# A change to a kernel

A Trainium2 kernel in raw Bass. Each change is traced through the code before it is run; then its result is given, and at the end why.

## The inputs

The reference program's inputs, by name, type and shape:

~~~text
L0_attn_X: float32 [2, 1024, 128]
L0_attn_W_qkv: float32 [128, 3072]
L0_attn_W_out: float32 [1024, 128]
L0_ffn_norm_weight: float32 [128]
L0_ffn_router_w: float32 [8, 128]
L0_ffn_sw1: float32 [128, 512]
L0_ffn_sb1: float32 [512]
L0_ffn_sw2: float32 [512, 128]
L0_ffn_sb2: float32 [128]
L0_ffn_ew1: float32 [8, 128, 512]
L0_ffn_eb1: float32 [8, 512]
L0_ffn_ew2: float32 [8, 512, 128]
L0_ffn_eb2: float32 [8, 128]
L1_attn_Wq: float32 [2048, 128]
L1_attn_Wk: float32 [2048, 128]
L1_attn_Wv: float32 [2048, 128]
L1_attn_Wo: float32 [128, 2048]
L1_attn_lambda_q1: float32 [8, 128]
L1_attn_lambda_k1: float32 [8, 128]
L1_attn_lambda_q2: float32 [8, 128]
L1_attn_lambda_k2: float32 [8, 128]
L1_attn_rms_scale: float32 [256]
L1_ffn_w1_w: float32 [512, 128]
L1_ffn_w1_s: float32 [512]
L1_ffn_w2_w: float32 [512, 128]
L1_ffn_w2_s: float32 [512]
L1_ffn_h1_w: float32 [512, 512]
L1_ffn_h1_s: float32 [512]
L1_ffn_h2_w: float32 [512, 512]
L1_ffn_h2_s: float32 [512]
L1_ffn_w3_w: float32 [128, 512]
L1_ffn_w3_s: float32 [128]
~~~

## The kernel

This version passes the check below. Parts that the changes do not touch are left out, as marked.

~~~python
import math
from contextlib import ExitStack
import concourse.bass as bass
from concourse import mybir
F32 = mybir.dt.float32
F32R = mybir.dt.float32r
ALU = mybir.AluOpType
ACT = mybir.ActivationFunctionType
AX = mybir.AxisListType
P = 128
EPS_LN = 1e-5
EPS_RMS0 = 1e-8
EPS_TOPK = 1e-6
EPS_RMS1 = 1e-5
LAMBDA_INIT = 0.8 - 0.6 * math.exp(-0.3 * 1)
BANK = 512
def sandwich_kernel(nc, t, out):
    B, SEQ, D = t["x"].shape
# ... lines 19 to 22 left out
    KT = SEQ // P
    H0, DH0 = t["l0_wv"].shape[0], 64
    H1, DH1 = t["l1_w"].shape[0], 128
    DV1 = 2 * DH1
    NE = t["ffn0_w1"].shape[1]
    NR = NE - 1
    HID = t["ffn0_w1"].shape[2]
    HT = HID // P
    SLOTS = B * KT
    assert D == P and B == 2 and KT == 8 and SEQ == 2 * BANK and HT == 4
    ctx = ExitStack()
    with ctx:
        def sem(name):
            return ctx.enter_context(nc.semaphore(name))
        def sb_in(scope):
            return lambda name, shape, dt=F32: scope.enter_context(nc.sbuf_tensor(name, shape, dt))
        ps_s = ctx.enter_context(nc.psum_tensor("ps_s", [P, 2, 2, BANK], F32))
        ps_t = ctx.enter_context(nc.psum_tensor("ps_t", [P, 2, BANK], F32))
        ps_o = ctx.enter_context(nc.psum_tensor("ps_o", [P, BANK], F32))
        ps_m = ctx.enter_context(nc.psum_tensor("ps_m", [P, BANK], F32))
# ... lines 43 to 69 left out
        a0_v = [sb(f"a0_v{b}", [P, KT, 2 * DH0], F32R) for b in range(B)]
        a0_p = [sb(f"a0_p{i}", [P, SEQ]) for i in range(4)]
        a0_pth = [sb(f"a0_pth{i}", [P, KT, BANK], F32R) for i in range(2)]
        a0_ptl = [sb(f"a0_ptl{i}", [P, KT, BANK], F32R) for i in range(2)]
# ... lines 74 to 104 left out
        WC = 4 * DH1 + DV1
        a1_w_raw = [sb(f"a1_w_raw{b}", [P, WC]) for b in range(B)]
        a1_w_hi = [sb(f"a1_w_hi{b}", [P, WC], F32R) for b in range(B)]
# ... lines 108 to 110 left out
        a1_vh = [sb(f"a1_vh{b}", [P, KT, DV1], F32R) for b in range(B)]
        a1_vl = [sb(f"a1_vl{b}", [P, KT, DV1], F32R) for b in range(B)]
        a1_p = [[sb(f"a1_p{i}{m}", [P, SEQ]) for m in range(2)] for i in range(2)]
        a1_ath = sb("a1_ath", [P, KT, P], F32R)
        a1_atl = sb("a1_atl", [P, KT, P], F32R)
        a1_on = [sb(f"a1_on{i}", [P, DV1]) for i in range(2)]
        a1_ot = [sb(f"a1_ot{i}", [P, DV1]) for i in range(2)]
        a1_sq = sb("a1_sq", [P, DV1])
# ... lines 119 to 121 left out
        a1_neglam = sb("a1_neglam", [P, H1])
        a1_lam = sb("a1_lam", [P, 4, H1])
        a1_lprod = sb("a1_lprod", [P, 2, H1])
        a1_lexp = sb("a1_lexp", [P, 2, H1])
        a1_negmax = sb("a1_negmax", [P, 2, 2])
        a1_sum = sb("a1_sum", [P, 2, 2])
        a1_rsum = sb("a1_rsum", [P, 2, 2])
        a1_c = sb("a1_c", [P, 2])
        a1_ss = sb("a1_ss", [P, 2])
        a1_r = sb("a1_r", [P, 2])
# ... lines 132 to 144 left out
        f1_wh = f1_w[:, 2 * HID:2 * HID + 2 * HT * HID].rearrange("p (w k n) -> p w k n", w=2, k=HT)
        f1_w3 = f1_w[:, 2 * HID + 2 * HT * HID:].rearrange("p (k n) -> p k n", k=HT)
        x_dram = t["x"].rearrange("b (t p) d -> p (b t) d", p=P)
        out_dram = out.rearrange("b (t p) d -> p (b t) d", p=P)
        S = {name: ctx.enter_context(nc.semaphore(name)) for name in (
            "pool_step", "norm_var", "norm_rstd", "waited", "x_lo", "x_turned", "x_hi", "ident_ready", "xst_ready",
            "y_zero", "y0_used", "y0_turned", "x1_ready", "dve_step", "out_stored",
            "a0_out_added", "a0_split_lo", "a0_split_in", "a0_o_out", "a0_out_in", "a0_p_normed", "a0_pt_lo",
            "a0_turned", "a0_pv", "a0_w_lo", "a0_wv_loaded", "a0_exped", "a0_scores", "a0_wo_loaded",
            "a0_split_hi", "a0_pt_hi", "a0_negmaxed", "a0_rsummed", "a0_wqk_loaded", "a0_w_hi",
            "f0_comb_ready", "f0_combT_in", "f0_combT_ready", "f0_small_loaded", "f0_bias_in", "f0_nT_ready",
            "f0_logits", "f0_exped", "f0_w1_hi_ready", "f0_y_started", "f0_w1_lo_ready", "f0_w2_loaded",
            "f0_relued", "f0_up", "f0_added", "f0_down",
# ... lines 158 to 164 stand in the diff
        )}
        S["x_loaded"] = [ctx.enter_context(nc.semaphore(f"x_loaded{i}")) for i in range(NC)]
        S["f0_w1_loaded"] = [ctx.enter_context(nc.semaphore(f"f0_w1_loaded{i}")) for i in range(NE)]
        S["a1_w_loaded"] = [ctx.enter_context(nc.semaphore(f"a1_w_loaded{i}")) for i in range(B)]
        def from0(count):
            return max(count, 0) if isinstance(count, int) else count
        def row(ap, h):
            if isinstance(h, int):
                return ap[h]
            return ap[bass.ds(h, 1)].rearrange("a p n -> (a p) n")
        def heads(eng, count, body):
            body(0, True, False)
            with eng.Fori(1, count - 1) as h:
# ... lines 178 to 198 left out
        def norm_stats(dve, n, par, src):
# ... lines 200 to 203 left out
            dve.sem_inc(S["waited"], 1)
# ... lines 205 to 207 left out
        def norm_apply(dve, n, par, src, dst):
            dve.wait_ge(S["norm_rstd"], n + 1)
            for i in range(TPC):
                ins = dve.tensor_scalar(dst(i), src(i), mv[:, par, i, 0:1], rstd[:, par, i:i + 1],
                                        ALU.subtract, ALU.mult)
            return ins
        def pool_rsqrt(pool, dst, src, eps):
            pool.tensor_scalar(dst, src, eps, None, ALU.add).then_inc(S["pool_step"], 1)
            pool.wait_ge(S["pool_step"], pool_steps.next())
            pool.sem_inc(S["waited"], 1)
            return pool.tensor_tensor(dst, dst, minus_half[:, 0:dst.shape[-1]], ALU.pow)
        def norm_rstd(pool, n, par):
            pool.wait_ge(S["norm_var"], n + 1)
            pool.sem_inc(S["waited"], 1)
            pool_rsqrt(pool, rstd[:, par, :], mv[:, par, :, 1], EPS_LN).then_inc(S["norm_rstd"], 1)
        def norm_rstd_rms(pool, n, par):
# ... lines 224 to 227 left out
            pool.sem_inc(S["waited"], 1)
            pool.tensor_tensor(msq[:, :], r, r, ALU.mult).then_inc(S["pool_step"], 1)
            pool.wait_ge(S["pool_step"], pool_steps.next())
            pool.sem_inc(S["waited"], 1)
            pool.tensor_tensor(msq[:, :], msq[:, :], mv[:, par, :, 1], ALU.mult).then_inc(S["pool_step"], 1)
            pool.wait_ge(S["pool_step"], pool_steps.next())
            pool.sem_inc(S["waited"], 1)
            pool_rsqrt(pool, r_rms[:, :], msq[:, :], EPS_RMS0).then_inc(S["pool_step"], 1)
            pool.wait_ge(S["pool_step"], pool_steps.next())
            pool.sem_inc(S["waited"], 1)
            pool.tensor_tensor(r, r, r_rms[:, :], ALU.mult).then_inc(S["norm_rstd"], 1)
        def add_and_norm(dve, n, c, src, dst):
# ... lines 240 to 242 left out
            dve.sem_inc(S["waited"], 1)
            xc = X[:, bass.ds(c * TPC, TPC), :]
            dve.tensor_tensor(xc, xc, xhat[:, :, :], ALU.add).then_inc(S["dve_step"], 1)
            dve.wait_ge(S["dve_step"], dve_steps.next())
            dve.sem_inc(S["waited"], 1)
            x_tile = lambda i: X[:, bass.ds(c * TPC + i, 1), :]
            norm_stats(dve, n + 1, 1, x_tile)
            return norm_apply(dve, n + 1, 1, x_tile, dst)
        def tile(buf, i):
            return buf[:, bass.ds(i, 1), :]
# ... lines 253 to 255 left out
        def turn_pe(pe, k, c, src):
            pe.wait_ge(S["x_lo"], from0(k - 1))
# ... lines 258 to 260 left out
        def turn_act(act, k, c, scale=1.0):
            act.wait_ge(S["x_turned"], k + 1)
            act.activation(xT_hi[:, c * BANK:(c + 1) * BANK], ps_t[:, c % 2, :], ACT.Copy, scale=scale)\
# ... lines 264 to 278 left out
        def input_dve(dve):
            dve.memset(ones[:, :], 1.0)
            dve.memset(Y[:, :, :], 0.0).then_inc(S["y_zero"], 1)
            for c in range(NC):
# ... lines 283 to 285 left out
                dve.wait_ge(S["x_turned"], from0(c - 1))
# ... lines 287 to 291 left out
        def input_pool(pool):
            pool.memset(minus_half[:, :], -0.5).then_inc(S["pool_step"], 1)
            pool.wait_ge(S["pool_step"], pool_steps.next())
            pool.sem_inc(S["waited"], 1)
# ... lines 296 to 313 left out
        def a0_piece(s, first, last):
            piece = A0_PIECES[s]
            if (first and piece[0] == "out" and piece[1] < 0) or (last and s in A0_NEXT):
                return None
            return piece
# ... lines 319 to 323 left out
        def a0_bank_free(pe, h, s, first, last):
            z = s - 1
            while z >= 0 and a0_piece(z, first, last) is None:
                z -= 1
            if (z >= 0 and A0_PIECES[z][0] == "out") or (z < 0 and not first):
# ... lines 329 to 331 left out
        def a0_pe_split(pe, piece):
            kind, b, half = piece
# ... lines 334 to 347 left out
        def a0_pe_turn(pe, g, q):
            pe.wait_ge(S["a0_p_normed"], g + 1)
            for half in range(2):
                pe.wait_ge(S["a0_pt_lo"], from0(2 * g + (half - 1)))
# ... lines 352 to 355 left out
        def a0_pe_pv(pe, n, of_head, quarter):
# ... lines 357 to 360 left out
            for kt in range(2 * quarter, 2 * quarter + 2):
                pe.matmul(ps_o[:, :], a0_v[b][:, kt, :], a0_pth[par][:, kt, :], start=kt == 0, stop=False)
                ins = pe.matmul(ps_o[:, :], a0_v[b][:, kt, :], a0_ptl[par][:, kt, :], start=False, stop=kt == KT - 1)
            if quarter == 3:
                ins.then_inc(S["a0_pv"], 1)
        def a0_pe(pe):
            pe.wait_ge(S["x_lo"], NC)
            pe.wait_ge(S["a0_w_lo"], 1)
            for i, s in enumerate(A0_NEXT):
# ... lines 370 to 372 left out
            def body(h, first, last):
                for s in range(SLOTS):
                    g = h * SLOTS + s
                    b, q = s // KT, s % KT
                    if s in (0, KT):
                        pe.wait_ge(S["a0_split_lo"], a0_splits(h, s - 1, last))
                    pe.wait_ge(S["a0_exped"], from0(g - 1))
# ... lines 380 to 385 left out
                    piece = a0_piece(s, first, last)
                    if piece is not None:
                        a0_bank_free(pe, h, s, first, last)
                        if piece[0] == "out":
                            if s == 11:
                                pe.wait_ge(S["a0_wo_loaded"], h * 16 + 16)
                            a0_pe_out(pe, h * 4 + piece[1], piece[1] % 2)
                        else:
# ... lines 394 to 397 left out
                            a0_pe_split(pe, piece)
                    if not (first and s < 2):
                        a0_pe_turn(pe, g - 2, (s - 2) % SLOTS)
                    n, quarter = (s - 6) // 4, (s - 6) % 4
                    if not (first and n < 0):
# ... lines 403 to 417 left out
        def a0_act_split(act, count, piece):
            kind, b, half = piece
# ... lines 420 to 424 left out
            elif kind == "q":
                ins = act.activation(a0_q[b][:, cols], ps_m[:, :], ACT.Copy, scale=DH0 ** -0.5)
# ... lines 427 to 429 left out
        def a0_dve_split(dve, count, piece):
            kind, b, half = piece
# ... lines 432 to 437 left out
            elif kind == "q":
                low = a0_q[b][DH0:2 * DH0, cols]
                ins = dve.scalar_tensor_tensor(out=low, in0=ps_m[DH0:2 * DH0, :], scalar=DH0 ** -0.5, in1=low,
                                               op0=ALU.mult, op1=ALU.subtract)
# ... lines 442 to 446 left out
        def a0_act(act):
            for i, s in enumerate(A0_NEXT):
# ... lines 449 to 455 left out
            def o_out(n, par):
                act.wait_ge(S["a0_pv"], n + 1)
                act.wait_ge(S["a0_out_in"], from0(n - 1))
                act.activation(a0_o[par][:, :], ps_o[:, :], ACT.Copy).then_inc(S["a0_o_out"], 1)
            def body(h, first, last):
                for s in range(SLOTS):
                    g = h * SLOTS + s
                    if s % 4 == 2 and not (first and s < 10):
                        o_out(h * 4 + (s - 10) // 4, (s - 10) // 4 % 2)
                    piece = a0_piece(s, first, last)
                    if piece is not None and piece[0] != "out":
                        a0_act_split(act, a0_splits(h, s, last), piece)
                    if not (first and s < 2):
                        q = (s - 2) % SLOTS
                        if q % 4 == 0:
                            act.wait_ge(S["a0_pv"], from0(h * 4 + ((s - 2) // 4 - 1)))
                        pt_hi(g - 2, q)
                    act.wait_ge(S["a0_negmaxed"], g + 1)
                    act.wait_ge(S["a0_turned"], from0(2 * g - 6))
# ... lines 475 to 482 left out
        def a0_dve(dve):
            for i, s in enumerate(A0_NEXT):
# ... lines 485 to 491 left out
            def add_out(n, of_head):
                dve.wait_ge(S["a0_out_in"], n + 1)
                dve.wait_ge(S["a0_out_added"], n)
                y = Yflat[:, of_head * BANK:(of_head + 1) * BANK]
                dve.tensor_tensor(y, ps_m[:, :], y, ALU.add).then_inc(S["a0_out_added"], 1)
            def rsum(g, s):
                col = slice(s % 4, s % 4 + 1)
                dve.wait_ge(S["a0_exped"], g + 1)
                dve.wait_ge(S["a0_p_normed"], from0(g - 3))
                dve.reciprocal(a0_rsum[:, col], a0_sum[:, col]).then_inc(S["a0_rsummed"], 1)
            def body(h, first, last):
                for s in range(SLOTS):
# ... lines 504 to 507 left out
                    if not (first and s < 1):
                        rsum(g - 1, (s - 1) % SLOTS)
                    piece = a0_piece(s, first, last)
                    if piece is not None and piece[0] == "out":
                        add_out(h * 4 + piece[1], piece[1] % 4)
                    elif piece is not None:
                        a0_dve_split(dve, a0_splits(h, s, last), piece)
                    if not (first and s < 2):
# ... lines 516 to 521 left out
            add_out(n - 2, 2)
            add_out(n - 1, 3)
        def a0_pool(pool):
            def weights(h):
                pool.wait_ge(S["a0_wqk_loaded"], h * 16 + 16)
                pool.sem_inc(S["waited"], 1)
                pool.tensor_scalar(a0_wqk_hi[:, :], a0_wqk_raw[:, :], 1.0, 0.0, ALU.mult, ALU.add)\
# ... lines 529 to 533 left out
            def scale(g, s):
                pool.wait_ge(S["a0_rsummed"], g + 1)
                pool.sem_inc(S["waited"], 1)
                pool.tensor_scalar(a0_p[s % 4][:, :], a0_p[s % 4][:, :], a0_rsum[:, s % 4:s % 4 + 1], 1.0,
                                   ALU.mult, ALU.mult).then_inc(S["a0_p_normed"], 1)
            def body(h, first, last):
                for s in range(SLOTS):
# ... lines 541 to 544 left out
                    if not (first and s < 1):
                        scale(g - 1, (s - 1) % SLOTS)
            heads(pool, H0, body)
            scale(H0 * SLOTS - 1, SLOTS - 1)
# ... lines 549 to 551 left out
        def a0_sp(sp):
            def body(h, first, last):
# ... lines 554 to 562 left out
        def f0_pre_pe(pe):
            pe.wait_ge(S["a0_out_added"], 4 * H0)
            for c in range(NC):
                pe.wait_ge(S["y0_used"], c)
                for i in range(TPC):
                    ins = pe.transpose(ps_o[:, i * P:(i + 1) * P], Yflat[:, (c * TPC + i) * P:(c * TPC + i + 1) * P],
# ... lines 569 to 592 left out
        def f0_pre_act(act):
            act.wait_ge(S["f0_small_loaded"], 16 * 4)
            for c in range(NC):
                act.wait_ge(S["x_turned"], TURN_A0 + c + 1)
                act.wait_ge(S["f0_logits"], from0(c - 1))
                act.activation(f0_nT[c % 2][:, :], ps_t[:, c % 2, :], ACT.Copy, scale=f0_nw[:, 0:1])\
                    .then_inc(S["f0_nT_ready"], 1)
                turn_act(act, TURN_A0 + c, c, scale=f0_nw[:, 0:1])
            act.wait_ge(S["f0_logits"], NC)
            act.activation(f0_prob[:, :, :], ps_m[:, 0:NT * NR].rearrange("p (t e) -> p t e", e=NR), ACT.Exp,
                           scale=-1.0).then_inc(S["f0_exped"], 1)
# ... lines 604 to 610 left out
        def f0_pre_dve(dve):
# ... lines 612 to 615 left out
            dve.sem_inc(S["waited"], 1)
            for c in range(NC):
                dve.wait_ge(S["y0_turned"], c + 1)
                dve.wait_ge(S["x_turned"], from0(TURN_A0 + c - 1))
                n = NORM_A0 + 2 * c
                src = lambda i: bank_tile(ps_o, i)
# ... lines 622 to 626 left out
                dve.tensor_tensor(xc, xc, xhat[:, :, :], ALU.add).then_inc(S["dve_step"], 1)
                dve.wait_ge(S["dve_step"], dve_steps.next())
                dve.sem_inc(S["waited"], 1)
# ... lines 630 to 641 left out
            step(dve.tensor_scalar(f0_tmp[:, :, :], f0_prob[:, :, :], 1.0, None, ALU.add))
            step(dve.reciprocal(f0_prob[:, :, :], f0_tmp[:, :, :]))
            for k, p in ((0, f0_prob), (1, f0_left)):
                step(dve.tensor_reduce(f0_top[k][:, :], p[:, :, :], AX.X, ALU.max))
                step(dve.tensor_tensor(f0_tmp[:, :, :], p[:, :, :], over_e(f0_top[k]), ALU.is_equal))
                step(dve.tensor_tensor(f0_tmp2[:, :, :], f0_tmp[:, :, :], rank, ALU.mult))
                step(dve.tensor_reduce(f0_idx[:, :], f0_tmp2[:, :, :], AX.X, ALU.max))
                step(dve.tensor_tensor(f0_one[k][:, :, :], f0_tmp2[:, :, :], over_e(f0_idx), ALU.is_equal))
                if k == 0:
                    step(dve.scalar_tensor_tensor(out=f0_left[:, :, :], in0=f0_one[0][:, :, :], scalar=-4.0,
                                                  in1=f0_prob[:, :, :], op0=ALU.mult, op1=ALU.add))
            step(dve.tensor_tensor(f0_den[:, :], f0_top[0][:, :], f0_top[1][:, :], ALU.add))
            step(dve.tensor_scalar(f0_den[:, :], f0_den[:, :], EPS_TOPK, None, ALU.add))
            step(dve.reciprocal(f0_idx[:, :], f0_den[:, :]))
            for k in range(2):
                step(dve.tensor_tensor(f0_top[k][:, :], f0_top[k][:, :], f0_idx[:, :], ALU.mult))
                step(dve.tensor_tensor(f0_one[k][:, :, :], f0_one[k][:, :, :], over_e(f0_top[k]), ALU.mult))
            dve.memset(f0_comb[:, :, NR:NE], 1.0)
            dve.tensor_tensor(f0_comb[:, :, 0:NR], f0_one[0][:, :, :], f0_one[1][:, :, :], ALU.add)\
# ... lines 661 to 669 left out
        def f0_sp(sp):
            sp.wait_ge(S["a0_out_added"], 4 * H0)
            for dst, name in ((f0_rw, "ffn0_rw"), (f0_nw, "ffn0_nw"), (f0_b2, "ffn0_b2")):
                sp.dma_start(dst[:, :], t[name]).then_inc(S["f0_small_loaded"], 16)
# ... lines 674 to 677 left out
        def f0_pe(pe):
# ... lines 679 to 682 left out
            with pe.Fori(0, NC) as c:
                x = bass.ds(c * BANK, BANK)
                def up(e):
                    for ht in range(HT):
                        if e == 0:
                            pe.wait_ge(S["f0_relued"], c * (NE * HT))
                        else:
                            pe.wait_ge(S["f0_relued"], from0(c * (NE * HT) + (HT * e + ht - 3)))
# ... lines 691 to 696 left out
                def down(e):
                    pe.wait_ge(S["f0_relued"], c * (NE * HT) + HT * (e + 1))
                    pe.wait_ge(S["f0_added"], from0(c * NE + max(e - 1, 0)))
# ... lines 700 to 709 left out
        def f0_act(act):
            with act.Fori(0, NC) as c:
                for e in range(NE):
                    for ht in range(HT):
                        act.wait_ge(S["f0_up"], c * (NE * HT) + (HT * e + ht + 1))
                        if ht == 0:
                            act.wait_ge(S["f0_down"], from0(c * NE + max(e - 1, 0)))
                        act.activation(f0_h[e % 2][ht][:, :], ps_s[:, ht // 2, ht % 2, :], ACT.Relu,
                                       bias=f0_b1[:, e, ht:ht + 1]).then_inc(S["f0_relued"], 1)
        def f0_dve(dve):
            dve.wait_ge(S["f0_y_started"], 1)
            with dve.Fori(0, NC) as c:
                dve_steps.enter(c, 4)
                for e in range(NE):
                    dve.wait_ge(S["f0_down"], c * NE + (e + 1))
                    dve.wait_ge(S["f0_added"], c * NE + e)
                    for i in range(TPC):
                        y = Y[:, bass.ds(c * TPC + i, 1), :]
                        w = f0_comb[:, bass.ds(c * TPC + i, 1), e:e + 1].rearrange("p a b -> p (a b)")
                        ins = dve.scalar_tensor_tensor(out=y, in0=bank_tile(ps_t[:, e % 2, :], i), scalar=w, in1=y,
                                                       op0=ALU.mult, op1=ALU.add)
                    ins.then_inc(S["f0_added"], 1)
                dve.wait_ge(S["f0_added"], c * NE + NE)
                dve.sem_inc(S["waited"], 1)
                y_tile = lambda i: Y[:, bass.ds(c * TPC + i, 1), :]
# ... lines 735 to 745 left out
        A1_FIRST = [piece for slot in HALF_BODY for piece in slot]
        NP1 = len(A1_FIRST)
        def a1_pieces(s, last):
            if last and s >= KT:
                return []
            return [(kind, 1 if s < KT else 0, half) for kind, half in HALF_BODY[s % KT]]
        def a1_splits(h, s, last, of_slot=99):
            n = sum(len(a1_pieces(z, last)) for z in range(s)) + min(of_slot, len(a1_pieces(s, last)) if s >= 0 else 0)
            return h * (2 * NP1) + (NP1 + n)
        def a1_pe_piece(pe, piece):
            kind, b, half = piece
            if kind == V:
                w = slice(4 * DH1, 4 * DH1 + DV1)
                for j in range(2):
                    k0 = b * SEQ + (half * 2 + j) * P
                    dst = ps_m[:, j * DV1:(j + 1) * DV1]
                    pe.matmul(dst, xT_hi[:, k0:k0 + P], a1_w_hi[b][:, w], start=True, stop=False)
                    pe.matmul(dst, xT_hi[:, k0:k0 + P], a1_w_lo[b][:, w], start=False, stop=False)
                    ins = pe.matmul(dst, xT_lo[:, k0:k0 + P], a1_w_hi[b][:, w], start=False, stop=True)
            else:
                w = slice(kind * DH1, (kind + 1) * DH1)
                x = slice(b * SEQ + half * BANK, b * SEQ + (half + 1) * BANK)
                pe.matmul(ps_m[:, :], a1_w_hi[b][:, w], xT_hi[:, x], start=True, stop=False)
                pe.matmul(ps_m[:, :], a1_w_hi[b][:, w], xT_lo[:, x], start=False, stop=False)
                ins = pe.matmul(ps_m[:, :], a1_w_lo[b][:, w], xT_hi[:, x], start=False, stop=True)
            ins.then_inc(S["a1_split_in"], 1)
        def a1_piece_parts(piece):
            kind, b, half = piece
# ... lines 774 to 780 left out
        def a1_act_piece(act, count, piece):
            hi, lo, src, scale = a1_piece_parts(piece)
            act.wait_ge(S["a1_split_in"], count)
            act.activation(hi, src, ACT.Copy, scale=scale).then_inc(S["a1_split_hi"], 1)
        def a1_dve_piece(dve, count, piece):
            hi, lo, src, scale = a1_piece_parts(piece)
            dve.wait_ge(S["a1_split_hi"], count)
            if scale == 1.0:
                ins = dve.tensor_tensor(lo, src, hi, ALU.subtract)
            else:
                ins = dve.scalar_tensor_tensor(out=lo, in0=src, scalar=scale, in1=hi, op0=ALU.mult, op1=ALU.subtract)
            ins.then_inc(S["a1_split_lo"], 1)
        def a1_pe_scores(pe, g, b, q, m):
            pe.wait_ge(S["a1_exped"], from0(2 * g + (m - 1)))
            for half in range(2):
                k = slice(half * BANK, (half + 1) * BANK)
                qs = slice(q * P, (q + 1) * P)
                dst = ps_s[:, m, half, :]
                pe.matmul(dst, a1_hi[b][Q1 + m][:, qs], a1_hi[b][K1 + m][:, k], start=True, stop=False)
                pe.matmul(dst, a1_hi[b][Q1 + m][:, qs], a1_lo[b][K1 + m][:, k], start=False, stop=False)
                ins = pe.matmul(dst, a1_lo[b][Q1 + m][:, qs], a1_hi[b][K1 + m][:, k], start=False, stop=True)
            ins.then_inc(S["a1_scores"], 1)
        def a1_pe_turn(pe, g, par):
            pe.wait_ge(S["a1_combined"], g + 1)
            for half in range(2):
                pe.wait_ge(S["a1_pt_lo"], from0(2 * g + (half - 1)))
                for j in range(4):
# ... lines 808 to 823 stand in the diff
            for j in range(2):
                ins = pe.transpose(ps_m[:, j * P:(j + 1) * P], a1_on[par][:, j * P:(j + 1) * P], ident[:, :])
            ins.then_inc(S["a1_ot_in"], 1)
        def a1_pe_out(pe, g, par, b):
            pe.wait_ge(S["a1_ot_out"], g + 1)
            for j in range(2):
                ins = pe.matmul(ps_m[:, 2 * P:3 * P], a1_ot[par][:, j * P:(j + 1) * P], a1_wo[b][:, j, :],
                                start=j == 0, stop=j == 1)
            ins.then_inc(S["a1_out_in"], 1)
        def a1_pe(pe):
            pe.wait_ge(S["f0_added"], NC * NE)
            for c in range(NC):
# ... lines 836 to 838 left out
            pe.matmul(ps_o[:, 0:2 * H1], ones[:, :], a1_lprod[:, :, :], start=True, stop=True)\
                .then_inc(S["a1_lsum_in"], 1)
            pe.wait_ge(S["x_lo"], TURN_F0 + NC)
            pe.wait_ge(S["a1_w_lo"], 1)
            for i, (kind, half) in enumerate(A1_FIRST):
                pe.wait_ge(S["a1_split_lo"], i)
                a1_pe_piece(pe, (kind, 0, half))
            pe.wait_ge(S["a1_lexped"], 1)
            def body(h, first, last):
                for s in range(SLOTS):
                    g = h * SLOTS + s
                    b, q = s // KT, s % KT
# ... lines 851 to 884 stand in the diff
            for c in range(NC):
                turn_act(act, TURN_F0 + c, c)
            act.wait_ge(S["a1_lsum_in"], 1)
            act.activation(a1_lexp[:, :, :], ps_o[:, 0:2 * H1].rearrange("p (m h) -> p m h", m=2), ACT.Exp)\
                .then_inc(S["a1_lexped"], 1)
            for i, (kind, half) in enumerate(A1_FIRST):
                a1_act_piece(act, i + 1, (kind, 0, half))
            def at_hi(g):
                act.wait_ge(S["a1_pv"], g)
                for half in range(2):
                    act.wait_ge(S["a1_turned"], 2 * g + (half + 1))
                    act.activation(a1_ath[:, half * 4:half * 4 + 4, :],
                                   ps_t[:, half, :].rearrange("p (t c) -> p t c", c=P), ACT.Copy)\
                        .then_inc(S["a1_pt_hi"], 1)
            def ot_out(g, par):
                act.wait_ge(S["a1_ot_in"], g + 1)
                act.activation(a1_ot[par][:, :], ps_m[:, 0:2 * P], ACT.Copy).then_inc(S["a1_ot_out"], 1)
            def softmax(g, par, m):
# ... lines 903 to 933 stand in the diff
                turn_dve(dve, TURN_F0 + c, c, ps_t[:, c % 2, :])
            dve.wait_ge(S["x_turned"], TURN_F0 + NC)
            dve.memset(Y[:, :, :], 0.0)
            def step(ins):
                ins.then_inc(S["dve_step"], 1)
                dve.wait_ge(S["dve_step"], dve_steps.next())
            dve.wait_ge(S["a1_lam_loaded"], 16)
            lam = a1_lam[:, :, :].rearrange("p (m w) h -> p m w h", w=2)
            dve.tensor_tensor(a1_lprod[:, :, :], lam[:, :, 0, :], lam[:, :, 1, :], ALU.mult)\
                .then_inc(S["a1_lprod_ready"], 1)
            dve.wait_ge(S["a1_lexped"], 1)
            step(dve.tensor_tensor(a1_neglam[:, :], a1_lexp[:, 1, :], a1_lexp[:, 0, :], ALU.subtract))
            step(dve.tensor_scalar(a1_neglam[:, :], a1_neglam[:, :], -LAMBDA_INIT, None, ALU.add))
            for i, (kind, half) in enumerate(A1_FIRST):
                a1_dve_piece(dve, i + 1, (kind, 0, half))
            def negmax(g, par, m):
                dve.wait_ge(S["a1_scores"], 2 * g + (m + 1))
                dve.tensor_reduce(a1_negmax[:, par, m:m + 1], ps_s[:, m, :, :], AX.XY, ALU.max, negate=True)\
                    .then_inc(S["a1_negmaxed"], 1)
            def at_lo(g):
                for half in range(2):
                    dve.wait_ge(S["a1_pt_hi"], 2 * g + (half + 1))
                    tiles = slice(half * 4, half * 4 + 4)
                    dve.tensor_tensor(a1_atl[:, tiles, :], ps_t[:, half, :].rearrange("p (t c) -> p t c", c=P),
                                      a1_ath[:, tiles, :], ALU.subtract).then_inc(S["a1_pt_lo"], 1)
            def add_out(g, tok_tile):
                dve.wait_ge(S["a1_out_in"], g + 1)
                y = Y[:, tok_tile, :]
# ... lines 962 to 1002 stand in the diff
            add_out(g - 1, SLOTS - 1)
        def a1_pool(pool):
            def weights(count, h, b):
                pool.wait_ge(S["a1_w_loaded"][b], h * 16 + 16)
                pool.sem_inc(S["waited"], 1)
                pool.tensor_scalar(a1_w_hi[b][:, :], a1_w_raw[b][:, :], 1.0, 0.0, ALU.mult, ALU.add)\
                    .then_inc(S["a1_w_hi"], 1)
                pool.wait_ge(S["a1_w_hi"], count)
                pool.tensor_tensor(a1_w_lo[b][:, :], a1_w_raw[b][:, :], a1_w_hi[b][:, :], ALU.subtract)\
                    .then_inc(S["a1_w_lo"], 1)
            def out_weights(h, b):
                if b == 0:
                    pool.wait_ge(S["a1_wo_loaded"], h * 16 + 16)
                    pool.sem_inc(S["waited"], 1)
                for j in range(2):
                    ins = pool.tensor_scalar(a1_wo[b][:, j, :], a1_wo_raw[:, j, :], a1_rms[:, j:j + 1],
                                             1.0 - LAMBDA_INIT, ALU.mult, ALU.mult)
                ins.then_inc(S["a1_wo_scaled"], 1)
            weights(1, 0, 0)
# ... lines 1022 to 1046 stand in the diff
                        pool.wait_ge(S["a1_out_in"], h * SLOTS)
                        pool.sem_inc(S["waited"], 1)
                        out_weights(h, 1)
                    if s == KT + 1 and not last:
                        pool.wait_ge(S["a1_split_in"], a1_splits(h, KT - 1, last))
                        weights(2 * h + 4, h + 1, 1)
                    if s == KT + 3 and not last:
                        pool.wait_ge(S["a1_out_in"], h * SLOTS + KT)
# ... lines 1055 to 1060 stand in the diff
            for b in range(B):
                sp.dma_start(a1_w_raw[b][:, :], t["l1_w"][0]).then_inc(S["a1_w_loaded"][b], 16)
            sp.dma_start(a1_lam[:, :, :], t["l1_lam"]).then_inc(S["a1_lam_loaded"], 16)
            sp.dma_start(a1_rms[:, :], t["l1_rms"]).then_inc(S["a1_rms_loaded"], 16)
            wo_raw = a1_wo_raw[:, :, :].rearrange("p a b -> p (a b)")
            sp.dma_start(wo_raw, t["l1_wo"][0]).then_inc(S["a1_wo_loaded"], 16)
            def body(h, first, last):
                if last:
                    return
                for b in range(B):
                    sp.wait_ge(S["a1_w_lo"], 2 * h + (b + 1))
                    sp.dma_start(a1_w_raw[b][:, :], row(t["l1_w"], h + 1)).then_inc(S["a1_w_loaded"][b], 16)
                sp.wait_ge(S["a1_wo_scaled"], 2 * h + 2)
                sp.dma_start(wo_raw, row(t["l1_wo"], h + 1)).then_inc(S["a1_wo_loaded"], 16)
            heads(sp, H1, body)
        F1_ITEMS = 3 * HT
        def f1_pre_dve(dve):
            for c in range(NC):
                dve.wait_ge(S["x_turned"], from0(TURN_A1 + c - 1))
                y_tile = lambda i: tile(Y, c * TPC + i)
                if c == 0:
                    dve.wait_ge(S["a1_added"], H1 * SLOTS)
# ... lines 1083 to 1104 left out
        def f1_pe(pe):
            pe.wait_ge(S["f1_w_ready"], 1)
            pe.wait_ge(S["x_lo"], 4 * NC)
            with pe.Fori(0, NC) as c:
                x = bass.ds(c * BANK, BANK)
                for ht in range(HT):
                    for w in range(2):
                        if ht < 2:
                            pe.wait_ge(S["f1_gelued"], c * (2 * HT))
                        else:
                            pe.wait_ge((S["f1_silued"], S["f1_gated"])[w], from0(c * HT + (ht - 1)))
# ... lines 1116 to 1119 left out
                for layer in range(2):
                    for ot in range(HT):
# ... lines 1122 to 1126 left out
                        for kt in range(HT):
                            if ot == 0:
                                pe.wait_ge(S["f1_split"], c * F1_ITEMS + (HT * layer + kt + 1))
                            w = f1_wh[:, layer, kt, cols]
                            pe.matmul(f1_bank(ot), w, f1_hi[layer][kt][:, :], start=kt == 0, stop=False)
                            ins = pe.matmul(f1_bank(ot), w, f1_lo[layer][kt][:, :], start=False, stop=kt == HT - 1)
                        ins.then_inc(S["f1_hidden"], 1)
                pe.wait_ge(S["f1_y_out"], c)
                for kt in range(HT):
                    pe.wait_ge(S["f1_split"], c * F1_ITEMS + (2 * HT + kt + 1))
                    pe.matmul(ps_o[:, :], f1_w3[:, kt, :], f1_hi[0][kt][:, :], start=kt == 0, stop=False)
                    ins = pe.matmul(ps_o[:, :], f1_w3[:, kt, :], f1_lo[0][kt][:, :], start=False, stop=kt == HT - 1)
# ... lines 1139 to 1144 left out
        def f1_act(act):
            act.wait_ge(S["f1_s_loaded"], 16)
            with act.Fori(0, NC) as c:
                for ht in range(HT):
                    act.wait_ge(S["f1_pre"], c * (2 * HT) + (2 * ht + 1))
                    act.wait_ge(S["f1_gated"], from0(c * HT + max(ht - 1, 0)))
                    act.activation(f1_a[ht % 2][:, :], f1_bank(2 * ht), ACT.Silu, scale=f1_s[:, ht:ht + 1])\
                        .then_inc(S["f1_silued"], 1)
                for layer in range(2):
                    for ot in range(HT):
# ... lines 1155 to 1157 left out
                        act.wait_ge(S["f1_split"], from0(c * F1_ITEMS + (item - 1)))
                        act.activation(f1_f[item % 2][:, :], f1_bank(ot), ACT.Gelu, scale=f1_s[:, k:k + 1])\
# ... lines 1160 to 1162 left out
                act.activation(f1_y[0][:, :], ps_o[:, :], ACT.Copy, scale=f1_s[:, 4 * HT:4 * HT + 1])\
                    .then_inc(S["f1_y_out"], 1)
        def f1_dve(dve):
            with dve.Fori(0, NC) as c:
                dve_steps.enter(c, 2)
                for item in range(F1_ITEMS):
                    f = f1_f[item % 2][:, :]
                    if item < HT:
                        dve.wait_ge(S["f1_silued"], c * HT + (item + 1))
                        dve.wait_ge(S["f1_pre"], c * (2 * HT) + (2 * item + 2))
                        dve.scalar_tensor_tensor(out=f, in0=f1_bank(2 * item + 1), scalar=f1_s[:, HT + item:HT + item + 1],
                                                 in1=f1_a[item % 2][:, :], op0=ALU.mult, op1=ALU.mult)\
# ... lines 1175 to 1178 left out
                    layer, kt = item // HT % 2, item % HT
                    dve.tensor_copy(f1_hi[layer][kt][:, :], f).then_inc(S["f1_hi_ready"], 1)
                    dve.wait_ge(S["f1_hi_ready"], c * F1_ITEMS + (item + 1))
                    dve.tensor_tensor(f1_lo[layer][kt][:, :], f, f1_hi[layer][kt][:, :], ALU.subtract)\
                        .then_inc(S["f1_split"], 1)
                dve.wait_ge(S["f1_y_turned"], c + 1)
                dve.sem_inc(S["waited"], 1)
# ... lines 1186 to 1191 left out
                xc = X[:, bass.ds(c * TPC, TPC), :]
                dve.tensor_tensor(xc, xc, xhat[:, :, :], ALU.add).then_inc(S["dve_step"], 1)
                dve.wait_ge(S["dve_step"], dve_steps.next())
                dve.sem_inc(S["waited"], 1)
# ... lines 1196 to 1201 left out
        def f1_load_sp(sp):
            sp.wait_ge(S["a1_added"], H1 * SLOTS)
# ... lines 1204 to 1261 left out
def kernel(**inputs):
# ... lines 1263 to 1267 left out
    D, H0, DH0, H1, HID, E = 128, 16, 64, 8, 512, 8
# ... lines 1269 to 1274 left out
    by_head = lambda a: a.reshape(H1, 2 * D, D).transpose(0, 2, 1)
# ... lines 1276 to 1279 left out
    arrays = {
# ... lines 1281 to 1291 left out
        "l1_wo": w["L1_attn_Wo"].reshape(D, H1, 2, D).transpose(1, 3, 2, 0).reshape(H1, D, 2 * D),
# ... lines 1293 to 1305 left out
~~~

## The check

Each version is built for the chip and then run in the instruction-level simulator with its race detector on. The run must end, and the outputs must be finite and agree with the reference within bounds. A version can fail by a data race, a semaphore race, a deadlock, NaN or inf, wrong values, a read of memory that it has not written, or a refusal by the build. The simulator fills memory that was never written with NaN and refuses most reads of bytes that still belong to an earlier tile.

## Change 1, to the kernel above

~~~diff
--- before.py
+++ after.py
@@ -158,7 +158,7 @@
             "a1_split_in", "a1_split_hi", "a1_split_lo", "a1_exped", "a1_scores", "a1_combined", "a1_pt_lo",
             "a1_turned", "a1_o_normed", "a1_pv", "a1_added", "a1_ot_in", "a1_ot_out", "a1_out_in",
             "a1_lprod_ready", "a1_lsum_in", "a1_w_lo", "a1_lexped", "a1_wo_scaled", "a1_pt_hi", "a1_negmaxed",
-            "a1_squared", "a1_lam_loaded", "a1_p2_scaled", "a1_rsummed", "a1_c_ready", "a1_rms_ready", "a1_w_hi",
+            "a1_squared", "a1_lam_loaded", "a1_rsummed", "a1_c_ready", "a1_rms_ready", "a1_w_hi",
             "a1_wo_loaded", "a1_rms_loaded", "a1_rms_eps",
             "f1_loaded", "f1_w_ready", "f1_gelued", "f1_pre", "f1_split", "f1_hidden", "f1_y_out", "f1_down",
             "f1_y_used", "f1_y_turned", "f1_s_loaded", "f1_gated", "f1_silued", "f1_hi_ready",
@@ -808,16 +808,17 @@
                     k0 = (half * 4 + j) * P
                     ins = pe.transpose(ps_t[:, half, j * P:(j + 1) * P], a1_p[par][0][:, k0:k0 + P], ident[:, :])
                 ins.then_inc(S["a1_turned"], 1)
-        def a1_pe_pv(pe, g, b):
-            pe.wait_ge(S["a1_o_normed"], g)
-            for kt in range(KT):
-                if kt % 4 == 0:
-                    pe.wait_ge(S["a1_pt_lo"], 2 * g + (kt // 4 + 1))
-                dst = ps_o[:, 0:DV1]
+        def a1_pe_pv(pe, g, b, half):
+            if half == 0:
+                pe.wait_ge(S["a1_o_normed"], g)
+            pe.wait_ge(S["a1_pt_lo"], 2 * g + (half + 1))
+            dst = ps_o[:, 0:DV1]
+            for kt in range(4 * half, 4 * half + 4):
                 pe.matmul(dst, a1_ath[:, kt, :], a1_vh[b][:, kt, :], start=kt == 0, stop=False)
                 pe.matmul(dst, a1_ath[:, kt, :], a1_vl[b][:, kt, :], start=False, stop=False)
                 ins = pe.matmul(dst, a1_atl[:, kt, :], a1_vh[b][:, kt, :], start=False, stop=kt == KT - 1)
-            ins.then_inc(S["a1_pv"], 1)
+            if half == 1:
+                ins.then_inc(S["a1_pv"], 1)
         def a1_pe_turn_o(pe, g, par):
             pe.wait_ge(S["a1_o_normed"], g + 1)
             pe.wait_ge(S["a1_added"], g)
@@ -851,34 +852,41 @@
                     if s % KT == 0:
                         pe.wait_ge(S["a1_split_lo"], a1_splits(h, s - 1, last))
                     a1_pe_scores(pe, g, b, q, 0)
+                    if not (first and s < 3):
+                        pe.wait_ge(S["a1_split_lo"], a1_splits(h, s - 1, last))
+                        a1_pe_turn_o(pe, g - 3, (s - 3) % 2)
                     if not (first and s < 2):
-                        pe.wait_ge(S["a1_split_lo"], a1_splits(h, s - 1, last))
-                        a1_pe_turn_o(pe, g - 2, s % 2)
-                    if not (first and s < 1):
-                        a1_pe_turn(pe, g - 1, (s - 1) % 2)
+                        a1_pe_pv(pe, g - 2, ((s - 2) % SLOTS) // KT, 0)
+                    if not (first and s < 3):
+                        if s == 3 or s == KT + 3:
+                            pe.wait_ge(S["a1_wo_scaled"], 2 * h + (1 + b))
+                        a1_pe_out(pe, g - 3, (s - 3) % 2, ((s - 3) % SLOTS) // KT)
                     if not (first and s < 2):
-                        if s == 2 or s == KT + 2:
-                            pe.wait_ge(S["a1_wo_scaled"], 2 * h + (1 + b))
-                        a1_pe_out(pe, g - 2, s % 2, ((s - 2) % SLOTS) // KT)
-                    a1_pe_scores(pe, g, b, q, 1)
+                        a1_pe_pv(pe, g - 2, ((s - 2) % SLOTS) // KT, 1)
                     pieces = a1_pieces(s, last)
                     if s % KT == 0 and pieces:
                         pe.wait_ge(S["a1_w_lo"], 2 * h + (2 if s == 0 else 3))
                     if pieces:
-                        pe.wait_ge(S["a1_added"], from0(g - 1))
+                        pe.wait_ge(S["a1_added"], from0(g - 2))
                         pe.wait_ge(S["a1_split_lo"], a1_splits(h, s - 1, last))
                         a1_pe_piece(pe, pieces[0])
-                    if not (first and s < 1):
-                        a1_pe_pv(pe, g - 1, ((s - 1) % SLOTS) // KT)
+                    a1_pe_scores(pe, g, b, q, 1)
                     if len(pieces) > 1:
                         pe.wait_ge(S["a1_split_lo"], a1_splits(h, s, last, 1))
                         a1_pe_piece(pe, pieces[1])
+                    if not (first and s < 1):
+                        a1_pe_turn(pe, g - 1, (s - 1) % 2)
             heads(pe, H1, body)
             g = H1 * SLOTS
+            a1_pe_turn_o(pe, g - 3, 1)
+            a1_pe_pv(pe, g - 2, 1, 0)
+            a1_pe_out(pe, g - 3, 1, 1)
+            a1_pe_pv(pe, g - 2, 1, 1)
+            a1_pe_turn(pe, g - 1, 1)
             a1_pe_turn_o(pe, g - 2, 0)
-            a1_pe_turn(pe, g - 1, 1)
+            a1_pe_pv(pe, g - 1, 1, 0)
             a1_pe_out(pe, g - 2, 0, 1)
-            a1_pe_pv(pe, g - 1, 1)
+            a1_pe_pv(pe, g - 1, 1, 1)
             a1_pe_turn_o(pe, g - 1, 1)
             a1_pe_out(pe, g - 1, 1, 1)
         def a1_act(act):
@@ -903,31 +911,33 @@
                 act.wait_ge(S["a1_negmaxed"], 2 * g + (m + 1))
                 act.activation(a1_p[par][m][:, :], ps_s[:, m, :, :], ACT.Exp, bias=a1_negmax[:, par, m:m + 1],
                                accum_out=a1_sum[:, par, m:m + 1]).then_inc(S["a1_exped"], 1)
-            def mean_square(g, par):
+            def sum_square(g, par):
                 act.wait_ge(S["a1_pv"], g + 1)
-                act.activation(a1_sq[:, :], ps_o[:, 0:DV1], ACT.Square, scale=DV1 ** -0.5,
+                act.activation(a1_sq[:, :], ps_o[:, 0:DV1], ACT.Square, scale=a1_rsum[:, par, 0:1],
                                accum_out=a1_ss[:, par:par + 1]).then_inc(S["a1_squared"], 1)
             def body(h, first, last):
                 for s in range(SLOTS):
                     g = h * SLOTS + s
                     if not (first and s < 2):
-                        ot_out(g - 2, s % 2)
+                        at_hi(g - 2)
                     if not (first and s < 1):
-                        at_hi(g - 1)
+                        softmax(g - 1, (s - 1) % 2, 1)
+                    if not (first and s < 3):
+                        ot_out(g - 3, (s - 3) % 2)
                     softmax(g, s % 2, 0)
-                    softmax(g, s % 2, 1)
-                    pieces = a1_pieces(s, last)
-                    if pieces:
-                        a1_act_piece(act, a1_splits(h, s, last, 1), pieces[0])
-                    if not (first and s < 1):
-                        mean_square(g - 1, (s - 1) % 2)
-                    if len(pieces) > 1:
-                        a1_act_piece(act, a1_splits(h, s, last, 2), pieces[1])
+                    if not (first and s < 2):
+                        sum_square(g - 2, s % 2)
+                    for i, piece in enumerate(a1_pieces(s, last)):
+                        a1_act_piece(act, a1_splits(h, s, last, i + 1), piece)
             heads(act, H1, body)
             g = H1 * SLOTS
+            at_hi(g - 2)
+            softmax(g - 1, 1, 1)
+            ot_out(g - 3, 1)
+            sum_square(g - 2, 0)
+            at_hi(g - 1)
             ot_out(g - 2, 0)
-            at_hi(g - 1)
-            mean_square(g - 1, 1)
+            sum_square(g - 1, 1)
             ot_out(g - 1, 1)
         def a1_dve(dve):
             for c in range(NC):
@@ -962,41 +972,50 @@
                 dve.tensor_tensor(y, ps_m[:, 2 * P:3 * P], y, ALU.add).then_inc(S["a1_added"], 1)
             def factors(g, h, par):
                 dve.wait_ge(S["a1_exped"], 2 * g + 2)
-                dve.wait_ge(S["a1_p2_scaled"], from0(g - 1))
+                dve.wait_ge(S["a1_combined"], from0(g - 1))
                 dve.reciprocal(a1_rsum[:, par, :], a1_sum[:, par, :]).then_inc(S["a1_rsummed"], 1)
                 dve.wait_ge(S["a1_rsummed"], g + 1)
-                dve.tensor_tensor(a1_c[:, par:par + 1], a1_rsum[:, par, 1:2], a1_neglam[:, bass.ds(h, 1)], ALU.mult)\
-                    .then_inc(S["a1_c_ready"], 1)
+                dve.sem_inc(S["waited"], 1)
+                dve.scalar_tensor_tensor(out=a1_c[:, par:par + 1], in0=a1_rsum[:, par, 1:2],
+                                         scalar=a1_sum[:, par, 0:1], in1=a1_neglam[:, bass.ds(h, 1)],
+                                         op0=ALU.mult, op1=ALU.mult).then_inc(S["a1_c_ready"], 1)
             def combine(g, par):
-                dve.wait_ge(S["a1_p2_scaled"], g + 1)
+                dve.wait_ge(S["a1_c_ready"], g + 1)
                 p1, p2 = (a1_p[par][m][:, :] for m in range(2))
-                dve.scalar_tensor_tensor(out=p1, in0=p1, scalar=a1_rsum[:, par, 0:1], in1=p2,
+                dve.scalar_tensor_tensor(out=p1, in0=p2, scalar=a1_c[:, par:par + 1], in1=p1,
                                          op0=ALU.mult, op1=ALU.add).then_inc(S["a1_combined"], 1)
             def norm_o(g, par):
                 dve.wait_ge(S["a1_rms_ready"], g + 1)
                 dve.wait_ge(S["a1_ot_in"], from0(g - 1))
-                dve.tensor_scalar(a1_on[par][:, :], ps_o[:, 0:DV1], a1_r[:, par:par + 1], None, ALU.mult)\
-                    .then_inc(S["a1_o_normed"], 1)
+                dve.tensor_scalar(a1_on[par][:, :], ps_o[:, 0:DV1], a1_r[:, par:par + 1], a1_rsum[:, par, 0:1],
+                                  ALU.mult, ALU.mult).then_inc(S["a1_o_normed"], 1)
             def body(h, first, last):
                 for s in range(SLOTS):
                     g = h * SLOTS + s
+                    if not (first and s < 2):
+                        at_lo(g - 2)
                     negmax(g, s % 2, 0)
                     if not (first and s < 1):
-                        at_lo(g - 1)
-                    if not (first and s < 2):
-                        add_out(g - 2, (s - 2) % SLOTS)
-                    negmax(g, s % 2, 1)
+                        factors(g - 1, h if s else h - 1, (s - 1) % 2)
+                    if not (first and s < 3):
+                        add_out(g - 3, (s - 3) % SLOTS)
+                    if not (first and s < 1):
+                        combine(g - 1, (s - 1) % 2)
                     pieces = a1_pieces(s, last)
                     if pieces:
                         a1_dve_piece(dve, a1_splits(h, s, last, 1), pieces[0])
-                    factors(g, h, s % 2)
-                    if not (first and s < 1):
-                        norm_o(g - 1, (s - 1) % 2)
+                    negmax(g, s % 2, 1)
+                    if not (first and s < 2):
+                        norm_o(g - 2, s % 2)
                     if len(pieces) > 1:
                         a1_dve_piece(dve, a1_splits(h, s, last, 2), pieces[1])
-                    combine(g, s % 2)
             heads(dve, H1, body)
             g = H1 * SLOTS
+            at_lo(g - 2)
+            factors(g - 1, H1 - 1, 1)
+            combine(g - 1, 1)
+            add_out(g - 3, SLOTS - 3)
+            norm_o(g - 2, 0)
             at_lo(g - 1)
             add_out(g - 2, SLOTS - 2)
             norm_o(g - 1, 1)
@@ -1022,25 +1041,18 @@
             weights(2, 0, 1)
             pool.wait_ge(S["a1_rms_loaded"], 16)
             out_weights(0, 0)
-            def p2_scale(g, par):
-                pool.wait_ge(S["a1_c_ready"], g + 1)
-                pool.sem_inc(S["waited"], 1)
-                p2 = a1_p[par][1][:, :]
-                pool.tensor_scalar(p2, p2, a1_c[:, par:par + 1], 1.0, ALU.mult, ALU.mult)\
-                    .then_inc(S["a1_p2_scaled"], 1)
             def rms(g, par):
                 pool.wait_ge(S["a1_squared"], g + 1)
                 pool.sem_inc(S["waited"], 1)
                 r = a1_r[:, par:par + 1]
-                pool.tensor_scalar(r, a1_ss[:, par:par + 1], EPS_RMS1, None, ALU.add).then_inc(S["a1_rms_eps"], 1)
+                pool.tensor_scalar(r, a1_ss[:, par:par + 1], 1.0 / DV1, EPS_RMS1, ALU.mult, ALU.add).then_inc(S["a1_rms_eps"], 1)
                 pool.wait_ge(S["a1_rms_eps"], g + 1)
                 pool.tensor_tensor(r, r, minus_half[:, 0:1], ALU.pow).then_inc(S["a1_rms_ready"], 1)
             def body(h, first, last):
                 for s in range(SLOTS):
                     g = h * SLOTS + s
-                    if not (first and s < 1):
-                        rms(g - 1, (s - 1) % 2)
-                    p2_scale(g, s % 2)
+                    if not (first and s < 2):
+                        rms(g - 2, s % 2)
                     if s == 1 and not last:
                         weights(2 * h + 3, h + 1, 0)
                     if s == 3:
@@ -1055,6 +1067,7 @@
                         pool.sem_inc(S["waited"], 1)
                         out_weights(h + 1, 0)
             heads(pool, H1, body)
+            rms(H1 * SLOTS - 2, 0)
             rms(H1 * SLOTS - 1, 1)
         def a1_sp(sp):
             sp.wait_ge(S["x1_ready"], NC)
~~~

### Trace

1. Hunks in order.
 - Hunk 1: drops semaphore `a1_p2_scaled`.
 - Hunk 2: `a1_pe_pv` is split into halves (ps_o; waits `a1_o_normed`, `a1_pt_lo`).
 - Hunk 3: PE slot order and tail; turn_o/out move from g-2 to g-3, pv from g-1 to g-2, turn to slot end, scores m=1 after piece 0.
 - Hunk 4: ACT; `mean_square` becomes `sum_square` with scale `a1_rsum`, the order is new, and softmax m=1 runs a slot late.
 - Hunk 5: DVE; `factors`, `combine`, `norm_o` and the order change.
 - Hunk 6: Pool; `p2_scale` goes, rms takes `1.0 / DV1`, with lag 2.
 - Hunk 7: Pool tail gains `rms(H1 * SLOTS - 2, 0)`.

2. Algebra. c = rsum1·sum0·neglam and p = p2·c + p1, so rsum0·p = rsum0·p1 + rsum1·neglam·p2, the old combination. `sum_square` accumulates (rsum0·o)², Pool forms ss/DV1 + eps, and `norm_o` multiplies by r and rsum0. Values agree. The two pointer scalars of `norm_o` share fp32, as the Trainium skill's VectorE page requires, and only ps_o is a PSUM tensor input. The ACT scale is a [P,1] SBUF operand, which its ScalarE page allows.

3. Slot g in full, middle trip g = 20.
 PE: scores(20,0), turn_o(17), pv0(18), out(17), pv1(18), piece0, scores(20,1), piece1, turn(19).
 ACT: at_hi(18), softmax(19,1), ot_out(17), softmax(20,0), sum_square(18), pieces.
 DVE: at_lo(18), negmax(20,0), factors(19), add_out(17), combine(19), piece0, negmax(20,1), norm_o(18), piece1.
 Pool: rms(18).

4. Is there a wait cycle? scores(20,0) needs exped 39, reached by softmax(19,0) in slot 19. turn_o(17) needs o_normed 18, from norm_o(17) in slot 19. pv0(18) needs pt_lo 37: at_lo(18) follows at_hi(18), which needs turned 37 from the end of PE slot 19 and pv 18. out(17) needs ot_out 18, behind softmax(19,1), which needs negmaxed 40 from DVE slot 19. piece0 needs added 18: add_out(17) is behind factors(19), which needs exped 40 from that same softmax. scores(20,1) needs exped 40. turn(19) needs combined 20 and pt_lo 37, 38. sum_square(18) needs pv 19, produced before piece0. norm_o(18) needs rms_ready 19 and ot_in 17. Every edge points backward.

5. First trips. Slot 0: `from0(g - 2)` gives 0; ACT runs softmax(0,0) and pieces; DVE negmax(0,1) awaits scores(0,1), which needs exped 0. Slot 1: softmax(0,1) makes exped 2, factors(0) and combine(0) follow, and turn(0) gets combined 1. Slot 2: pv(0). Slot 3: turn_o(0), out(0), with wo_scaled 1. At slot 11, b=1 asks wo_scaled 2, supplied by Pool slot 3. No cycle.

6. Tail, g = 128. PE: turn_o(125), pv0(126), out(125), pv1(126), turn(127), turn_o(126), pv0(127), out(126), pv1(127), turn_o(127), out(127). ACT supplies at_hi(126), softmax(127,1), ot_out(125), sum_square(126), at_hi(127), ot_out(126), sum_square(127), ot_out(127). DVE supplies at_lo(126), factors and combine(127), add_out(125) to tile 13, norm_o(126), at_lo(127), add_out(126), norm_o(127), add_out(127). turn_o(127) needs added 127, from add_out(126). Pool runs rms(126), rms(127). The counts raised once a tile close at 128 each; exped, raised twice a tile, at 256.

7. ps_m is one bank for pieces, turn_o and out. Can a reader overlap a PE write? turn_o(17) waits split_lo of slot 19's pieces and added 17. out(17) waits ot_out 18, so ACT has left the bank. piece0 waits `from0(g - 2)` = 18, so add_out(17) has read it. piece1 waits for piece0's split_lo. The ACT and DVE piece reads are chained by `a1_split_hi`. Closed.

8. ps_o: pv0(18) waits o_normed 18, i.e. norm_o(17) has read. Half 1 continues with start false; the out between halves goes to ps_m, so its `first_mm` clears another bank's bits (the Trainium skill's PSUM page limits the clear to the addressed bank). sum_square waits pv, and norm_o waits rms_ready, which follows squared. Closed. ps_t: turn(19) half 0 waits pt_lo 37, half 1 waits 38. ps_s: scores(20,m) waits exped 39+m.

9. Is `a1_rsum` overwritten while ACT reads it? factors(19) writes par 1, last read by sum_square(17) and norm_o(17). norm_o(17) sits in DVE slot 19 and waited rms_ready 18, hence squared 18. ACT's new read in sum_square(18) follows factors(18) through rsummed, c_ready, combined 19, turn, at_lo and pv 19. The later norm_o read on DVE comes after its own rsummed wait. Closed.

10. `a1_sum[:, par, 0:1]` is newly read as a scalar by factors(19), after exped 40. Its next writer softmax(21,0) waits negmaxed 43, and negmax(21,0) follows combine(19), which waited c_ready 20. `a1_c` is read after that same wait: the explicit self-wait covers the same-engine read-after-write warned of on the VectorE page. `a1_negmax` par m is rewritten by negmax(20,m) after factors(18) waited exped 38.

11. `a1_p`: softmax(20,0) writes p[0][0], last read by turn(18). ACT's at_hi(18) waited turned 38. p[0][1] is read by combine(18), and softmax(20,1) waits negmaxed 42, later on DVE. `a1_ath`: at_hi(18) waits pv 18. `a1_on`: norm_o(18) waits ot_in 17, so turn_o(16) is done. `a1_r`: rms(18) follows pv 19, hence o_normed 18. `a1_ot`: ot_out(17) waits ot_in 18, behind out(15) on PE. All ordered.

12. Head index: `factors(g - 1, h if s else h - 1, ...)`. At s=0 of head 1 the tile is 15 of head 0, column 0; the tail uses H1-1. For `first`, s≥1, so -1 is never formed. Output weights: Pool slot 3 rewrites wo[1] after out_in h·16, whose last out is in PE slot 2. Slot 11 rewrites wo[0] after out_in h·16+8, whose out is in slot 10. Neither blocks.

13. V buffers. pv of tile 7 moves from slot 8 to slot 9, while slot 8's pieces write batch 0 of the next head. ACT's piece waits only `a1_split_in`. If HALF_BODY's first slot held V, `a1_vh[0]` would be overwritten before pv(7). Formerly piece 0 there preceded pv and piece 1 followed it. V in slot 9 or later is safe, since pv1 precedes piece0. HALF_BODY stands in left-out lines 735 to 745, so this stays an open exposure without a printed fault. Q and K pieces always write the other batch than the slot's scores, also with m=1 moved.

14. Removed waits: p2_scaled was awaited only by factors and combine, and both now use combined and c_ready. No printed line still names it. Pool no longer touches `a1_p`.

15. Weighing: every printed dependency closes, and the algebra holds. The riskiest new access is ACT's and DVE's late read of `a1_rsum`, closed by `dve.wait_ge(S["a1_rms_ready"], g + 1)` ahead of the next factors on that parity. The remaining doubt is the unseen place of V in HALF_BODY. The forecast is a pass.

Verdict before the run: it passes the check (chance of passing: 80 in 100).

### Result

The version failed with a data race.

~~~text
RaceCondition: Single-core race (core 0)
WRITE(a1_w_hi0) without proper synchronization with prior op READ(a1_w_hi0) which is PE instruction #5923, but this WRITE is only synchronized with PE instructions through #5904.
Prior Instruction I-5097 :  PE Matmult out=[dt.float32@ps_m_set:[[512, 128], [1, 512]]] in=[dt.float32r@xT_lo_set:[[2048, 128], [1, 512]], dt.float32r@a1_w_hi0_set+256:[[768, 128], [1, 128]]] start_tensor_calc=False stop_tensor_calc=False tile_size=(128, 128) tile_position=(0, 0) 
Current Instruction I-11223 :  PL TensorScalarPtr out=[dt.float32r@a1_w_hi0_set:[[768, 128], [1, 768]]] in=[dt.float32@a1_w_raw0_set:[[768, 128], [1, 768]], 1, 0] op0=AluOpType.mult reverse0=False op1=AluOpType.add reverse1=False apply_transpose=False is_tensor_scalar_addr=False is_scalar_tensor_tensor=False is_tensor_tensor_scan=False negate_second_output=False  update:S[a1_w_hi]++1
~~~

## Trying a fix

Pool's `tensor_scalar` in `weights` overwrites `a1_w_hi0` while PE instruction #5923 may still read it; Pool is ordered only behind PE through #5904. That matmul reads columns 256 to 383 with `xT_lo`, a batch 0 piece of `a1_pe_piece`. At head 0, slot 1, `weights(3, 1, 0)` waits for its DMA only. Formerly `rms(g - 1)` ran first: `a1_squared` 1 needed `a1_pv` 1, behind every `A1_FIRST` piece on PE. With `if not (first and s < 2)` around `rms(g - 2)`, head 0 has no rms by slot 1, and the `p2_scale` waits are gone too. In later heads `rms(g - 2)` still covers slot 15. Pool must wait for the buffer's readers: `a1_split_in` at `a1_splits(h, -1, last)`, as slot `KT + 1` does for batch 1; `a1_wo` has its `a1_out_in` waits.

~~~diff
--- before.py
+++ after.py
@@ -1055,4 +1055,5 @@
                         rms(g - 2, s % 2)
                     if s == 1 and not last:
+                        pool.wait_ge(S["a1_split_in"], a1_splits(h, -1, last))
                         weights(2 * h + 3, h + 1, 0)
                     if s == 3:
~~~

The count is h * 2 * NP1 + NP1: all `A1_FIRST` pieces for head 0, and all pieces through slot 15 of the head before otherwise. PE issues them before slot 1 and needs this `weights` only at slot 8, so no cycle appears. PE's later increments follow the counted ones. The doubt left is step 13: a V piece in the first slot of `HALF_BODY` would overwrite `a1_vh[0]` before the later pv. That place is unseen but seems unlikely. Chance of passing: 85 in 100.

The patched version failed with a data race.

~~~text
RaceCondition: Single-core race (core 0)
WRITE(a1_rsum) without proper synchronization with prior op READ(a1_rsum) which is DVE instruction #1760, but this WRITE is only synchronized with DVE instructions through #1759.
Prior Instruction I-1546 : DVE TensorScalarPtr wait:S[a1_ot_in]>=0 out=[dt.float32@a1_on0_set:[[256, 128], [1, 256]]] in=[dt.float32@ps_o_set:[[512, 128], [1, 256]], dt.float32@a1_r_set:[[2, 128], [1, 1]], dt.float32@a1_rsum_set:[[4, 128], [1, 1]]] op0=AluOpType.mult reverse0=False op1=AluOpType.mult reverse1=False apply_transpose=False is_tensor_scalar_addr=False is_scalar_tensor_tensor=False is_tensor_tensor_scan=False negate_second_output=False  update:S[a1_o_normed]++1
Current Instruction I-1557 : DVE Reciprocal wait:S[a1_combined]>=1 out=[dt.float32@a1_rsum_set:[[4, 128], [1, 2]]] in=[dt.float32@a1_sum_set:[[4, 128], [1, 2]]]  update:S[a1_rsummed]++1
~~~

### A second try, on top of the first

The first fault is gone, and a second one that it hid now shows. The reciprocal of `factors(2)`, which waits `a1_combined` for 1, overwrites `a1_rsum` of parity 0 while DVE instruction #1760, `norm_o(0)` writing `a1_on0`, may still read it as its second scalar. DVE is ordered behind itself only through #1759: by the code, `negmax(2, 1)`, which stands just before `norm_o(0)` and reaches `factors(2)` through `softmax(2, 1)` and the `a1_exped` wait. The change's new scalar `a1_rsum[:, par, 0:1]` in `norm_o` set it off; program order alone, on which step 9 leans, does not close it. `factors(g)` has to wait for `norm_o(g - 2)`, the increment g - 1 of `a1_o_normed`. The `a1_combined` wait stays, for `a1_c` read by `combine(g - 2)`.

~~~diff
--- before.py
+++ after.py
@@ -974,4 +974,5 @@
                 dve.wait_ge(S["a1_exped"], 2 * g + 2)
                 dve.wait_ge(S["a1_combined"], from0(g - 1))
+                dve.wait_ge(S["a1_o_normed"], from0(g - 1))
                 dve.reciprocal(a1_rsum[:, par, :], a1_sum[:, par, :]).then_inc(S["a1_rsummed"], 1)
                 dve.wait_ge(S["a1_rsummed"], g + 1)
~~~

`norm_o(g - 2)` stands in DVE slot g and `factors(g)` in slot g + 1, also across heads and in the tail, so the count g - 1 is always issued before the wait and no cycle appears. `from0` gives 0 for the first tile. ACT's read in `sum_square` is ordered through `a1_squared` and `a1_rms_ready`. Other reuses rechecked close by waits. The V pieces of the left-out `HALF_BODY` remain the open risk. Chance of passing: 84 in 100.

The patched version passed the check.

The run confirms that both races are gone; the patched version was not run on a chip. It cures them with waits that name the missing readers. In head 0 the Pool wait is needed; in later heads `rms(g - 2)` already gave that order. The DVE wait gives up issuing the reciprocal before `norm_o(g - 2)` has completed. The schedule of the change stays whole, and the printed lines show no further place to mend.

## Why change 1 failed

A write after a read on another engine needs a wait that the reader's progress feeds. The first message shows this, and the Trainium skill's architecture page calls unsynced concurrent access a real hazard. A chip could load head 1 weights into head 0 projections (not run).

The check also asks for order after one engine's own compute read: a wait or an explicit drain before the write. Before the change `combine(g - 2)` was the reader, ahead of `negmax(g, 1)`, so the `a1_exped` wait covered it; `norm_o(g - 2)` stands behind `negmax(g, 1)`. That this second race is a fault on a chip is not shown: DVE takes its instructions in order, and `at_lo(g - 1)` and `negmax(g + 1, 0)` stand between that read and the reciprocal, so there the DVE wait may only answer the check. The Pool wait orders two engines that nothing else ordered.

The trace in hindsight. Step 12 checked Pool's output weights and skipped the call above them, `weights(2 * h + 3, h + 1, 0)`. Step 5 ran slots 0 and 1 without Pool. Step 14, "p2_scaled was awaited only by factors and combine", followed the removed semaphore but not the wait inside the removed block, `pool.wait_ge(S["a1_c_ready"], g + 1)`.

Listing Pool's waits in slots 0 and 1 of head 0 would have shown none left on PE ahead of that call, while the sibling call at `s == KT + 1` has its own `a1_split_in` wait.

Step 9 closed DVE's own read of `a1_rsum` by the place of `norm_o` in program order. The wait on `a1_rms_ready` that step 15 relies on holds back the start of `norm_o` and covers ACT's read; it does not show that `norm_o` has finished. The second run refused exactly that, so the claim that "every printed dependency closes" failed in two places. Step 13's doubt about V brought no fault: the patched version keeps that schedule and passes.

To carry over. When a block is removed from an engine or its lag grows, list the waits it carried and check every later overwrite on that engine in the peeled first trip, where the remaining waits may be skipped. When an instruction gains an operand, find the wait that shows this read has completed before the next write, on its own engine too.
